# Feed-forward first pass: blocks 4 to 10 of the gate/up product moved to split float32r operands, low halves formed by accumulating DMA

A Trainium2 kernel in raw Bass, reviewed for correctness before it was run.

## The reference

~~~python
import numpy as np
import jax
import jax.numpy as jnp
def _softmax(x, axis=-1):
    return jax.nn.softmax(x, axis=axis)
def _gelu(x):
    return jax.nn.gelu(x, approximate=True)
def _silu(x):
    return jax.nn.silu(x)
def _sigmoid(x):
    return jax.nn.sigmoid(x)
def _layernorm(x, axis=-1, eps=1e-05):
    m = jnp.mean(x, axis=axis, keepdims=True)
    v = jnp.var(x, axis=axis, keepdims=True)
    return (x - m) / jnp.sqrt(v + eps)
def _scatter_add(tgt, idx, src, axis=0):
    return tgt.at[idx].add(src)
def _segment_sum(src, seg, n):
    return jax.ops.segment_sum(src, seg, n)
kernel_name = 'mk_audio_tower_d1_tok_audfeat2048_r4_aa2db9'
def setup_inputs(seed: int=0):
    np.random.seed(seed)
    _w = jnp.asarray
    def _rec_inputs():
        import jax
        import jax.numpy as jnp
        _rk = jax.random.key(seed)
        x = -0.000520686 + 1.00062 * jax.random.normal(jax.random.fold_in(_rk, 1), (64, 750, 1), jnp.float32)
        return x
    x = _rec_inputs()
    def _L0_tok_setup():
        import jax, jax.numpy as jnp
        import numpy as np
        PATCH_LEN = 128
        D_MODEL = 512
        BATCH = 128
        SEQ_LEN = 4096
        FEATURES = 1
        key = jax.random.key(seed)
        k1, k2, k3 = jax.random.split(key, 3)
        x = jax.random.normal(k1, (BATCH, SEQ_LEN, FEATURES), dtype=jnp.float32)
        W = jax.random.normal(k2, (D_MODEL, PATCH_LEN), dtype=jnp.float32) * (1.0 / np.sqrt(PATCH_LEN))
        b = jax.random.normal(k3, (D_MODEL,), dtype=jnp.float32) * 0.01
        return {'x': x, 'W': W, 'b': b}
    _L0_tok_all = _L0_tok_setup()
    _L0_tok_in = {k: v for k, v in _L0_tok_all.items() if k in ('W', 'b')}
    del _L0_tok_all
    def _L0_attn_setup():
        import jax, jax.numpy as jnp
        import numpy as np
        import math
        NUM_HEADS = 16
        HEAVY_RATIO = 0.1
        RECENT_RATIO = 0.1
        ROPE_THETA = 10000.0
        def _rotate_half(x):
            d = x.shape[-1]
            return jnp.concatenate([-x[..., d // 2:], x[..., :d // 2]], axis=-1)
        def _rope(q, k, seq_len, head_dim, dtype):
            inv_freq = 1.0 / ROPE_THETA ** (jnp.arange(0, head_dim, 2, dtype=jnp.float32) / head_dim)
            pos = jnp.arange(seq_len, dtype=jnp.float32)
            freqs = pos[:, None] * inv_freq[None, :]
            emb = jnp.concatenate([freqs, freqs], axis=-1)
            cos = jnp.cos(emb).astype(dtype)[None, None]
            sin = jnp.sin(emb).astype(dtype)[None, None]
            q = q * cos + _rotate_half(q) * sin
            k = k * cos + _rotate_half(k) * sin
            return (q, k)
        key = jax.random.key(seed)
        ks = jax.random.split(key, 5)
        b, s, h = (1, 512, 512)
        return {'hidden_states': jax.random.normal(ks[0], (b, s, h), dtype=jnp.float32), 'Wq': jax.random.normal(ks[1], (h, h), dtype=jnp.float32) * 0.02, 'Wk': jax.random.normal(ks[2], (h, h), dtype=jnp.float32) * 0.02, 'Wv': jax.random.normal(ks[3], (h, h), dtype=jnp.float32) * 0.02, 'Wo': jax.random.normal(ks[4], (h, h), dtype=jnp.float32) * 0.02}
    _L0_attn_all = _L0_attn_setup()
    _L0_attn_in = {k: v for k, v in _L0_attn_all.items() if k in ('Wq', 'Wk', 'Wv', 'Wo')}
    del _L0_attn_all
    def _L0_ffn_setup():
        import jax, jax.numpy as jnp
        import numpy as np
        HIDDEN = 512
        INTER = 2048
        BATCH, LOCAL_SEQ = (2, 1024)
        key = jax.random.key(seed)
        k1, k2, k3 = jax.random.split(key, 3)
        h_shard = jax.random.normal(k1, (BATCH, LOCAL_SEQ, HIDDEN), dtype=jnp.float32)
        w_gate_up = jax.random.normal(k2, (2 * INTER, HIDDEN), dtype=jnp.float32) * 0.02
        w_down = jax.random.normal(k3, (HIDDEN, INTER), dtype=jnp.float32) * 0.02
        return {'h_shard': h_shard, 'w_gate_up': w_gate_up, 'w_down': w_down}
    _L0_ffn_all = _L0_ffn_setup()
    _L0_ffn_in = {k: v for k, v in _L0_ffn_all.items() if k in ('w_gate_up', 'w_down')}
    del _L0_ffn_all
    return {'x': x, 'L0_tok_W': _L0_tok_in['W'], 'L0_tok_b': _L0_tok_in['b'], 'L0_attn_Wq': _L0_attn_in['Wq'], 'L0_attn_Wk': _L0_attn_in['Wk'], 'L0_attn_Wv': _L0_attn_in['Wv'], 'L0_attn_Wo': _L0_attn_in['Wo'], 'L0_ffn_w_gate_up': _L0_ffn_in['w_gate_up'], 'L0_ffn_w_down': _L0_ffn_in['w_down']}
def reference(x, L0_tok_W, L0_tok_b, L0_attn_Wq, L0_attn_Wk, L0_attn_Wv, L0_attn_Wo, L0_ffn_w_gate_up, L0_ffn_w_down):
    import jax
    import jax.numpy as jnp
    def _L0_tok_ref(x, W, b):
        import jax, jax.numpy as jnp
        import numpy as np
        PATCH_LEN = 128
        D_MODEL = 512
        BATCH = 128
        SEQ_LEN = 4096
        FEATURES = 1
        B, S, F = x.shape
        P = PATCH_LEN
        stride = P // 2
        starts = jnp.arange(0, S - P + 1, stride)
        idx = starts[:, None] + jnp.arange(P)
        patches = x[:, idx, :].reshape(B, starts.shape[0], P * F)
        patches = patches[:, :, :P]
        return jnp.einsum('bnp,dp->bnd', patches, W) + b
    def _L0_attn_ref(hidden_states, Wq, Wk, Wv, Wo):
        import jax, jax.numpy as jnp
        import numpy as np
        import math
        NUM_HEADS = 16
        HEAVY_RATIO = 0.1
        RECENT_RATIO = 0.1
        ROPE_THETA = 10000.0
        def _rotate_half(x):
            d = x.shape[-1]
            return jnp.concatenate([-x[..., d // 2:], x[..., :d // 2]], axis=-1)
        def _rope(q, k, seq_len, head_dim, dtype):
            inv_freq = 1.0 / ROPE_THETA ** (jnp.arange(0, head_dim, 2, dtype=jnp.float32) / head_dim)
            pos = jnp.arange(seq_len, dtype=jnp.float32)
            freqs = pos[:, None] * inv_freq[None, :]
            emb = jnp.concatenate([freqs, freqs], axis=-1)
            cos = jnp.cos(emb).astype(dtype)[None, None]
            sin = jnp.sin(emb).astype(dtype)[None, None]
            q = q * cos + _rotate_half(q) * sin
            k = k * cos + _rotate_half(k) * sin
            return (q, k)
        b, s, hidden = hidden_states.shape
        H = NUM_HEADS
        d = hidden // H
        def proj(W):
            return (hidden_states @ W.T).reshape(b, s, H, d).transpose(0, 2, 1, 3)
        q, k, v = (proj(Wq), proj(Wk), proj(Wv))
        q, k = _rope(q, k, s, d, hidden_states.dtype)
        scores = jnp.einsum('bhqd,bhkd->bhqk', q, k) / math.sqrt(d)
        neg = jnp.finfo(scores.dtype).min
        i = jnp.arange(s)[:, None]
        j = jnp.arange(s)[None, :]
        causal = jnp.where(j <= i, jnp.array(0.0, scores.dtype), neg)
        scores = jnp.maximum(scores + causal, neg)
        heavy_budget = int(HEAVY_RATIO * s)
        recent_budget = int(RECENT_RATIO * s)
        tmp_attn = jax.nn.softmax(scores.astype(jnp.float32), axis=-1).astype(scores.dtype)
        tmp_sum = jnp.sum(tmp_attn, axis=-2)
        _, topk_idx = jax.lax.top_k(tmp_sum, heavy_budget)
        heavy_mask = jnp.any(topk_idx[..., :, None] == jnp.arange(s)[None, None, None, :], axis=-2)
        band = jnp.abs(i - j) <= recent_budget
        mask = heavy_mask[:, :, None, :] | band[None, None]
        scores = jnp.where(mask, scores, neg)
        probs = jax.nn.softmax(scores.astype(jnp.float32), axis=-1).astype(q.dtype)
        attn = jnp.einsum('bhqk,bhkd->bhqd', probs, v)
        attn = attn.transpose(0, 2, 1, 3).reshape(b, s, hidden)
        return attn @ Wo.T
    def _L0_ffn_ref(h_shard, w_gate_up, w_down):
        import jax, jax.numpy as jnp
        import numpy as np
        HIDDEN = 512
        INTER = 2048
        BATCH, LOCAL_SEQ = (2, 1024)
        batch, local_seq, hidden = h_shard.shape
        gate_up = jnp.einsum('bsh,oh->bso', h_shard, w_gate_up)
        gate, up = jnp.split(gate_up, 2, axis=-1)
        h = jax.nn.silu(gate) * up
        out = jnp.einsum('bsi,hi->bsh', h, w_down)
        return out
    h = _L0_tok_ref(x, L0_tok_W, L0_tok_b)
    h = h + _L0_attn_ref(_layernorm(h, axis=-1), L0_attn_Wq, L0_attn_Wk, L0_attn_Wv, L0_attn_Wo)
    h = h + _L0_ffn_ref(_layernorm(h, axis=-1), L0_ffn_w_gate_up, L0_ffn_w_down)
    return h
_drawn_inputs = setup_inputs
def setup_inputs(seed=0):
    import zlib
    import numpy as np
    out = dict(_drawn_inputs(seed))
    spreads = {}
    factors = {'L0_tok_b': 5.564, 'L0_attn_Wq': 3.09, 'L0_attn_Wk': 3.075}
    for name, (base, spread) in spreads.items():
        noise = np.random.default_rng([zlib.crc32(name.encode()), seed]).standard_normal(out[name].shape)
        drawn = base * np.exp(spread * noise) if base else spread * noise
        out[name] = jnp.asarray(drawn.astype(out[name].dtype))
    for name, factor in factors.items():
        out[name] = (out[name] * factor).astype(out[name].dtype)
    return out
~~~

## The kernel before

This version passed the check below.

Parts that the change does not touch are left out, as marked.

~~~python
from contextlib import ExitStack
import concourse.bass as bass
from concourse import mybir
F32 = mybir.dt.float32
F32R = mybir.dt.float32r
ALU = mybir.AluOpType
ACT = mybir.ActivationFunctionType
AX_X = mybir.AxisListType.X
P = 128
B, SEQ = 64, 750
PATCH, STRIDE = 128, 64
NPOS = len(range(0, SEQ - PATCH + 1, STRIDE))
TOK = NPOS * B
NT = TOK // P
D, H, HD = 512, 16, 32
KT = D // P
NG, GB, NQ = 2, 32, 4
HQ = H // NQ
DH = HQ * HD
INTER = 2048
NB = INTER // P
FW = 2 * KT * P + D
BR = 32
EPS = 1e-5
BIG = 3.4028234663852886e38
CUTS = {"ident": P, "cos": NPOS * HD, "sin": NPOS * HD, "band": NPOS * NPOS, "rank": NPOS, "batch": P, "quad": NQ,
        "causal": NPOS * NPOS, "quarter": P, "low": 1, "sign": 1, "place": 9 * HQ * NPOS}
CONSTS = sum(CUTS.values())
QUADRANTS = [[(0, n) for n in range(0, 4)], [(0, n) for n in range(4, 8)],
             [(g, n) for g in range(2) for n in (8, 9)],
             [(1, n) for n in range(0, 4)], [(1, n) for n in range(4, 8)]]
PARTS = [(0, 4), (4, 8), (8, 10)]
PROJECT = [(x, g, n) for g in range(NG) for x in "kqv" for n in range(len(PARTS))]
ROTATE = [item for item in PROJECT if item[0] != "v" and item[1] == 0]
DRAIN = [item for item in PROJECT if item not in ROTATE]
CHUNKS = [(0, 7), (7, 9)]
TURN = [(x, n) for n in range(len(PARTS)) for x in "kq"]
NORMS = [(0, t) for t in range(NT)] + [(1, t) for t in (1, 0, 2, 4, 3)]
LN2 = {t: n for n, (ln, t) in enumerate(NORMS) if ln == 1}
WHOLE = 2
UNITS = [(0, 1, (0, 4), (7, 6, 5, 4)), (0, 0, (0, 4), (3, 2, 1, 0)), (0, 2, (0, 2), (9, 8)),
         (1, 2, (2, 4), (9, 8)), (1, 4, (0, 4), (7, 6, 5, 4)), (1, 3, (0, 4), (3, 2, 1, 0))]
VALUES = [(unit[0], i) for unit in UNITS for i in unit[3]]
WO = [1, 0, 2, 4, 3]
POOL_SCORES = [(1, 5), (1, 7)]
POOL_VALUES = [(0, 9), (0, 8), (1, 8), (1, 7), (1, 4)]
SOFTMAX = [(0, 0, (0, 7)), (0, 0, (7, 10)), (0, 1, (0, 8)), (0, 1, (8, 10)),
           (1, 0, (0, 10)), (1, 1, (0, 10))]
MASKED = [step for step in SOFTMAX if step[1] == 1]
MEAN_BANK, FOLD_BANK, BIAS_BANK, EMBED_BANK, SCALE_BANK = 7, 0, 7, [4, 5, 6, 1, 2], [5, 4]
PROJECT_BANK = [1, 2, 4, 3, 5, 6, 4, 1, 6, 0, 3, 2, 5, 4, 1, 6, 7, 0]
CHUNK_BANK, SCORE_BANK = [1, 3], [2, 5]
UNIT_BANK = [5, 2, 2, 3, 4, 2]
WO_BANK = {1: 3, 0: 1, 2: 7, 4: 3, 3: 7}
LN2_BANK = {1: 3, 0: 4, 2: 4, 4: 2, 3: 3}
A, Z = 0, 1
FIRST, TILES = (0, 2), (2, 3)
GATE = (((5, 0), (6, 0)), ((5, 0), (7, 0)))
UP = (((5, 2 * P), (6, 2 * P)), ((6, 0), (0, 0)))
DOWN = ((0, 1), (2, 3, 4))
SLOTS = 4
NS = 5
S0 = NB - NS
def slot_of(g, i):
    return next((t, q) for t, tile in enumerate(QUADRANTS) for q, item in enumerate(tile) if item == (g, i))
def part_of(i):
    return next(n for n, (a, b) in enumerate(PARTS) if a <= i < b)
def columns(unit):
    _, t, (a, b), _ = UNITS[unit]
    return slice(P * t + GB * a, P * t + GB * b)
def audio_tower(nc, patches, w_tok, w_dims, b_tok, w_k, w_q, w_v, w_o, w_ffn, consts, out):
    ctx = ExitStack()
    with ctx:
        def sb(name, shape, dt=F32, stack=ctx):
            return stack.enter_context(nc.sbuf_tensor(name, shape, dt))
        def sem(name):
            return ctx.enter_context(nc.semaphore(name))
        def f32(ap):
            return ap.bitcast(F32)
        ps = ctx.enter_context(nc.psum_tensor("ps", [P, 8, 512], F32))
        const = sb("const", [P, CONSTS])
        at, cut = 0, {}
        for name, width in CUTS.items():
            cut[name] = const[:, at:at + width]
            at += width
        stage = sb("stage", [P, 4, 2048])
        wo = sb("wo", [P, KT, D])
        whole_mem = ExitStack()
# ... lines 89 to 116 left out
        early_mem.close()
        wgu = sb("wgu", [P, 2, 2, 2 * KT * P], F32R)
        wd = sb("wd", [P, 2, 2, D], F32R)
        hT = sb("hT", [P, 2, 2, 3 * P], F32R)
        ob = sb("ob", [P, 3, D])
        silu = sb("silu", [P, 2, 3 * P])
        apart = sb("apart", [P, NT, NQ])
        scale = sb("scale", [P, NG, NPOS])
        tcos, tsin = (sb(n, [P, NG, NPOS, HD]) for n in ("tcos", "tsin"))
        by_cos, by_sin = (sb(n, [P, 2, 4 * DH]) for n in ("by_cos", "by_sin"))
# ... lines 127 to 132 left out
        xs = sb("xs", [P, 2, KT, 2 * P], F32R)
        dma_pat, dma_tok, dma_dims, dma_bias, dma_const = (sem(n) for n in ("dma_pat", "dma_tok", "dma_dims", "dma_bias", "dma_const"))
        dma_stage = [sem(f"dma_stage{n}") for n in range(4)]
        dma_out, dma_wo = sem("dma_out"), sem("dma_wo")
        share_set, average_set, quarter_set, neghalf_set = (sem(n) for n in ("share_set", "average_set", "quarter_set", "neghalf_set"))
        bias_high, bias_low = sem("bias_high"), sem("bias_low")
        mean_mm, centred_set = sem("mean_mm"), sem("centred_set")
        tok_mm, h_sb, ln_mv, ln_var, ln_pow, xn_ready = (sem(n) for n in ("tok_mm", "h_sb", "ln_mv", "ln_var", "ln_pow", "xn_ready"))
        apart_set, scale_mm, scale_sb = sem("apart_set"), sem("scale_mm"), sem("scale_sb")
        fold_mm, fold_sb, fold_bias_mm, fold_bias_hi, fold_bias_read, fold_bias_set = (
            sem(n) for n in ("fold_mm", "fold_sb", "fold_bias_mm", "fold_bias_hi", "fold_bias_read", "fold_bias_set"))
        product_set, chunk_mm, chunk_sb, place_mm, placed = (
            sem(n) for n in ("product_set", "chunk_mm", "chunk_sb", "place_mm", "placed"))
        xnT_mm, xT_hi, xT_lo = sem("xnT_mm"), sem("xT_hi"), sem("xT_lo")
        project_mm, rot_read, key_sum, query_sum, drained, turned = (
            sem(n) for n in ("project_mm", "rot_read", "key_sum", "query_sum", "drained", "turned"))
        score_pool, score_sum = sem("score_pool"), sem("score_sum")
        exp_in, exp_out = sem("exp_in"), sem("exp_out")
        probs, pv_dve, pv_pool, pv_mm = sem("probs"), sem("pv_dve"), sem("pv_pool"), sem("pv_mm")
        attn_sb, wo_mm = sem("attn_sb"), sem("wo_mm")
        gu_mm, silu_done, gu_prod, down_mm, out_sb = (
            [sem(f"{n}_{p}") for p in "ab"] for n in ("gu_mm", "silu_done", "gu_prod", "down_mm", "out_sb"))
        wgu_hi, wgu_lo, wd_hi, wd_lo, hT_hi, hT_lo = (sem(n) for n in ("wgu_hi", "wgu_lo", "wd_hi", "wd_lo", "hT_hi", "hT_lo"))
        dve_step, xf_sb, xs_hi, xs_lo = (sem(n) for n in ("dve_step", "xf_sb", "xs_hi", "xs_lo"))
        def repeated(ap, dim, n):
            ap = ap.unsqueeze(dim)
            return ap.broadcast_to([n if d == dim else size for d, size in enumerate(ap.shape)])
        def mm3(pe, dst, lhs, rhs, first, last):
            for n, (a, b) in enumerate(((0, 0), (0, 1), (1, 0))):
                ins = pe.matmul(dst, lhs[a], rhs[b], start=first and n == 0, stop=last and n == 2)
            return ins
        def rotated(eng, g, i):
            n = part_of(i) + 1
            if g:
                eng.wait_ge(turned, 2 * n)
            else:
                eng.wait_ge(key_sum, n)
                eng.wait_ge(query_sum, n)
        def values_arrived(eng, g):
            eng.wait_ge(drained, 1 + DRAIN.index(("v", g, len(PARTS) - 1)))
        def products(i):
            return prod[:, i * (i + 1) // 2:(i + 1) * (i + 2) // 2]
        def key_products(eng, g, i):
# ... lines 176 to 182 left out
        def value_number(item):
            return sum((k in POOL_VALUES) == (item in POOL_VALUES) for k in VALUES[:VALUES.index(item) + 1])
        def stage_count(p, i, slot):
            before = (slot < SLOTS - 1) + p * NB // SLOTS
            return i * (16 // SLOTS) + (16 * (before + 1) - slot * (16 // SLOTS))
        def store(eng, t, q, buffer):
            g, i = QUADRANTS[t][q]
# ... lines 190 to 192 left out
        def _(sp):
# ... lines 194 to 196 left out
            sp.dma_start(dims[:, :, :].rearrange("p k n -> p (k n)"), w_dims).then_inc(dma_dims, 16)
            sp.dma_start(stage[:, 0, :], w_k).then_inc(dma_stage[0], 16)
            sp.dma_start(const[:, :], consts).then_inc(dma_const, 16)
            sp.dma_start(stage[:, 1, :], w_q).then_inc(dma_stage[1], 16)
            sp.dma_start(stage[:, 2, :], w_v).then_inc(dma_stage[2], 16)
            sp.dma_start(wo[:, :, :].rearrange("p k n -> p (k n)"), w_o).then_inc(dma_wo, 16)
            def block_load(i):
                slot = i % SLOTS
                sp.dma_start(stage[:, slot, 0:FW], w_ffn[i]).then_inc(dma_stage[slot], 16)
            def tile_out(p, u, quarters):
                sp.wait_ge(out_sb[p], u + 1)
# ... lines 208 to 213 left out
            for i in range(NB):
                sp.wait_ge(down_mm[A], i + 1 if i < NB - 1 else NB - 1 + TILES[A])
                block_load((i + SLOTS) % NB)
            for u in range(TILES[A]):
                tile_out(A, u, range(NQ))
            with sp.Fori(0, NB // SLOTS - 1) as n:
                for u in range(SLOTS):
                    sp.wait_ge(wgu_lo, SLOTS * n + (NS + u + 1))
                    sp.wait_ge(wd_lo, SLOTS * n + (NS + u + 1))
                    sp.dma_start(stage[:, u, 0:FW], w_ffn[bass.ds(SLOTS * n + (SLOTS + u), 1)].rearrange("o p n -> (o p) n"))\
                      .then_inc(dma_stage[u], 16)
            for u in range(TILES[Z]):
# ... lines 226 to 228 left out
        def _(pool):
            def low(dst, src, hi, done):
                pool.tensor_tensor(dst, src, f32(hi), ALU.subtract).then_inc(done, 1)
            def power(n):
                t = NORMS[n][1]
                pool.wait_ge(ln_var, n + 1)
                pool.tensor_tensor(rs0[:, t], var[:, t], neghalf[:, :], ALU.pow).then_inc(ln_pow, 1)
            def key_add(n):
                pool.wait_ge(rot_read, n + 1)
                a, b = PARTS[n]
                pool.tensor_tensor(k_all[:, 0, a:b].rearrange("p i n -> p (i n)"), by_cos[:, n % 2, 0:DH * (b - a)],
                                   by_sin[:, n % 2, 0:DH * (b - a)], ALU.add).then_inc(key_sum, 1)
            def scores(g, i):
                rotated(pool, g, i)
                key_products(pool, g, i).then_inc(score_pool, 1)
            def values(g, i):
                pool.wait_ge(probs, 1 + [m[0] == g and i in range(*m[2]) for m in MASKED].index(True))
                values_arrived(pool, g)
                value_products(pool, g, i).then_inc(pv_pool, 1)
            def lo_down(i, ring, slot):
                pool.wait_ge(wd_hi, i + (NS + 1))
                low(wd[:, ring, 1], stage[:, slot, 2 * KT * P:FW], wd[:, ring, 0], wd_lo)
            pool.memset(neghalf[:, :], -0.5).then_inc(neghalf_set, 1)
            pool.wait_ge(neghalf_set, 1)
            pool.wait_ge(neghalf_set, 1)
            for n in range(3):
                power(n)
            key_add(0)
            key_add(1)
            key_add(2)
            power(3)
            power(4)
            power(LN2[1])
            power(LN2[0])
            pool.wait_ge(turned, 2)
            values(0, 9)
            values(0, 8)
            scores(1, 5)
            scores(1, 7)
            values(1, 8)
            values(1, 7)
            values(1, 4)
            power(LN2[2])
            power(LN2[4])
            power(LN2[3])
            with pool.Fori(0, NB // SLOTS) as n:
                for u in range(SLOTS):
                    lo_down(SLOTS * n + u, u % 2, u)
        @block.scalar
        def _(act):
            def split_hi(dst, src, done):
                act.activation(dst, src, ACT.Copy).then_inc(done, 1)
            def embedded(t):
                act.wait_ge(tok_mm, t + 1)
                act.activation(h[:, t], ps[:, EMBED_BANK[t], :], ACT.Copy).then_inc(h_sb, 1)
            def folded(x):
                act.wait_ge(fold_mm, x + 1)
                act.activation(fold[:, x], ps[:, FOLD_BANK, :], ACT.Copy).then_inc(fold_sb, 1)
            def folded_bias(x):
                act.wait_ge(fold_bias_mm, x + 1)
                bank = ps[:, BIAS_BANK, 0:DH]
                split_hi(fold_hi[:, x], bank, fold_bias_hi)
                act.activation(fold_part[:, x], bank, ACT.Copy, scale=cut["low"]).then_inc(fold_bias_read, 1)
            def chunk_out(n):
                a, b = CHUNKS[n]
                rows = HQ * (b * (b + 1) - a * (a + 1)) // 2
                act.wait_ge(chunk_mm, n + 1)
                act.activation(sums[0:rows, n], ps[0:rows, CHUNK_BANK[n], 0:P], ACT.Copy).then_inc(chunk_sb, 1)
            def drain(item):
                x, g, n = item
# ... lines 299 to 302 left out
                if x == "v":
                    act.wait_ge(scale_sb, g + 1)
                    for i in range(a, b):
                        last = act.activation(v_all[:, g, i], src[:, DH * (i - a):DH * (i - a + 1)], ACT.Copy, scale=scale[:, g, i:i + 1])
                else:
                    dst = {"k": k_all, "q": q_all}[x]
                    last = act.activation(dst[:, g, a:b].rearrange("p i n -> p (i n)"), src[:, 0:DH * (b - a)], ACT.Copy)
                last.then_inc(drained, 1)
            def hi_xT(n):
# ... lines 312 to 315 left out
            def exponential(n):
                part = slice(*SOFTMAX[n][2])
                act.wait_ge(exp_in, n + 1)
                act.activation(pr[:, part], pr[:, part], ACT.Exp).then_inc(exp_out, 1)
            def hi_attn(u):
                act.wait_ge(pv_mm, VALUES.index((UNITS[u][0], UNITS[u][3][-1])) + 1)
                a, b = UNITS[u][2]
                split_hi(attn[:, :, columns(u)],
                         ps[:, UNIT_BANK[u], :].rearrange("p (k n) -> p k n", k=KT)[:, :, GB * a:GB * b], attn_sb)
            def whole_tokens(t):
                act.wait_ge(xnT_mm, LN2[t] + 1 - NT)
                split_hi(xf[:, :, P * t:P * (t + 1)], ps[:, LN2_BANK[t], :].rearrange("p (k n) -> p k n", k=KT), xf_sb)
            def hi_gu(i, ring, slot):
                act.wait_ge(dma_stage[slot], stage_count(Z, i, slot))
                split_hi(wgu[:, ring, 0], stage[:, slot, 0:2 * KT * P], wgu_hi)
            def hi_whole():
                act.wait_ge(xf_sb, 2)
                split_hi(xs[:, 0], xf, xs_hi)
            def hi_weights(i):
                slot, ring = i % SLOTS, i % 2
                act.wait_ge(dma_stage[slot], stage_count(A, i, slot))
                if i >= S0 + 2:
                    act.wait_ge(gu_mm[A], 2 * (i - 1))
                split_hi(wgu[:, ring, 0], stage[:, slot, 0:2 * KT * P], wgu_hi)
                if i >= S0 + 2:
                    act.wait_ge(down_mm[A], i - 1)
                hi_down(i, ring, slot)
            def hi_down(i, ring, slot):
                split_hi(wd[:, ring, 0], stage[:, slot, 2 * KT * P:FW], wd_hi)
            act.wait_ge(dma_bias, 16)
            split_hi(bias_hi[:, :], bias_raw[:, :], bias_high)
            for t in range(3):
                embedded(t)
            act.wait_ge(dma_const, 16)
            split_hi(quarter[:, :], cut["quarter"], quarter_set)
            folded(0)
            folded_bias(0)
            folded(1)
            folded_bias(1)
            embedded(3)
            embedded(4)
# ... lines 357 to 369 left out
            act.activation(warm[:, :], neghalf[:, :], ACT.Silu)
            hi_attn(0)
            hi_attn(1)
            whole_tokens(1)
            drain(("v", 1, 0))
# ... lines 375 to 377 left out
            def silu_gate(p, i, ring):
                (gate, at) = GATE[p][ring]
                act.wait_ge(gu_mm[p], 2 * i + (2 if p == A else 1))
                act.activation(silu[:, ring, 0:P * TILES[p]], ps[:, gate, at:at + P * TILES[p]], ACT.Silu).then_inc(silu_done[p], 1)
            def first_pass(i):
                silu_gate(A, i, i % 2)
                if i >= S0:
                    act.wait_ge(gu_prod[A], i + 1)
                    split_hi(hT[:, i % 2, 0, 0:2 * P], gu[:, i % 2, 0:2 * P], hT_hi)
            def second_pass(i, u, first=False, next_gu=True, next_down=True):
                ring = u % 2
                silu_gate(Z, i, ring)
                if next_gu:
                    act.wait_ge(gu_mm[Z], 2 * i + 2)
                    act.wait_ge(wgu_lo, i + (NS + 1))
                    hi_gu(i + 2, ring, (u + 2) % SLOTS)
                act.wait_ge(gu_prod[Z], i + 1)
                if not first:
                    act.wait_ge(down_mm[Z], i - 1)
                split_hi(hT[:, ring, 0], gu[:, ring], hT_hi)
                if next_down:
                    if not (isinstance(i, int) and i < 1):
                        act.wait_ge(down_mm[Z], i)
                        act.wait_ge(wd_lo, i + NS)
                    hi_down(i + 1, 1 - ring, (u + 1) % SLOTS)
            for i in range(4):
                first_pass(i)
            hi_attn(2)
            for i in range(4, 7):
                first_pass(i)
            exponential(4)
            for i in range(7, 9):
                first_pass(i)
            exponential(5)
            hi_whole()
            for i in range(9, 12):
                if i + 1 >= S0:
                    hi_weights(i + 1)
                first_pass(i)
            hi_attn(3)
            hi_attn(4)
            hi_weights(13)
            first_pass(12)
            hi_attn(5)
            hi_xT(LN2[2])
            hi_weights(14)
            first_pass(13)
            hi_xT(LN2[4])
            hi_weights(15)
            first_pass(14)
            hi_gu(0, 0, 0)
            hi_xT(LN2[3])
            first_pass(15)
            act.wait_ge(down_mm[A], NB - 1)
            hi_down(0, 0, 0)
            hi_gu(1, 1, 1)
            act.wait_ge(down_mm[A], NB - 1 + TILES[A])
            second_pass(0, 0, first=True)
            second_pass(1, 1, first=True)
            with act.Fori(0, NB // SLOTS - 1) as n:
                for u in range(SLOTS):
                    second_pass(SLOTS * n + (u + 2), (u + 2) % SLOTS)
            second_pass(NB - 2, 2, next_gu=False)
            second_pass(NB - 1, 3, next_gu=False, next_down=False)
# ... lines 442 to 446 left out
        def _(dve):
# ... lines 448 to 452 left out
            def statistics(n):
                ln, t = NORMS[n]
                if ln == 0:
                    dve.wait_ge(h_sb, t + 1)
                else:
                    dve.wait_ge(wo_mm, WO.index(t) + 1)
                    step(dve.tensor_tensor(h[:, t], ps[:, WO_BANK[t], :], h[:, t], ALU.add))
                step(dve.bn_stats(stats[:, t], h[:, t]))
                dve.bn_aggr(mv[:, t], stats[:, t]).then_inc(ln_mv, 1)
                dve.wait_ge(ln_mv, n + 1)
                dve.tensor_scalar(var[:, t], mv[:, t, 1:2], EPS, None, ALU.add).then_inc(ln_var, 1)
                dve.wait_ge(ln_var, n + 1)
                step(dve.tensor_scalar(half[:, t], var[:, t], -0.5, None, ALU.mult))
            def inverse_root(n):
                t = NORMS[n][1]
                dve.wait_ge(ln_pow, n + 1)
                step(dve.tensor_scalar(rs1[:, t], half[:, t], rs0[:, t], rs0[:, t], ALU.mult, ALU.mult))
                step(dve.tensor_scalar(rstd[:, t], rs1[:, t], 1.5, rs0[:, t], ALU.add, ALU.mult))
            def normalise(n):
                inverse_root(n)
# ... lines 473 to 486 left out
            def bias_join(x):
                dve.wait_ge(fold_bias_hi, x + 1)
                dve.wait_ge(fold_bias_read, x + 1)
                dve.scalar_tensor_tensor(fold_bias[:, x], f32(fold_hi[:, x]), cut["sign"], fold_part[:, x], ALU.mult, ALU.add)\
                   .then_inc(fold_bias_set, 1)
            def tables(g):
                dve.wait_ge(scale_mm, g + 1)
                dve.tensor_copy(scale[:, g], ps[:, SCALE_BANK[g], 0:NPOS]).then_inc(scale_sb, 1)
                dve.wait_ge(scale_sb, g + 1)
                for table, angle in ((tcos, "cos"), (tsin, "sin")):
# ... lines 497 to 510 left out
            def rotate(x, n):
# ... lines 512 to 520 left out
                if x == "q":
                    dve.wait_ge(rot_read, m + 1)
                    dve.tensor_tensor(q_all[:, 0, a:b].rearrange("p i n -> p (i n)"), by[0], by[1], ALU.add).then_inc(query_sum, 1)
            def turn(x, n):
                m = TURN.index((x, n))
# ... lines 526 to 531 left out
                step(last)
                dve.tensor_tensor(raw, by[0], by[1], ALU.add).then_inc(turned, 1)
            def scores(g, i):
                if (g, i) in POOL_SCORES:
# ... lines 536 to 588 left out
            def mask(part):
# ... lines 590 to 592 left out
                step(dve.tensor_tensor(rows(sm, part), rows(sm, part), rows(keep, part), ALU.min))
            def values(g, *queries):
                values_arrived(dve, g)
                for i in queries:
# ... lines 597 to 643 left out
            softmax_out(2)
            values(0, 7, 6, 5, 4, 3, 2, 1, 0)
            softmax_out(3)
            statistics(3)
# ... lines 648 to 655 left out
            turn("k", 0)
            def lo_gu(i, ring, slot):
                dve.wait_ge(wgu_hi, i + (NS + 1))
                dve.tensor_tensor(wgu[:, ring, 1], stage[:, slot, 0:2 * KT * P], f32(wgu[:, ring, 0]), ALU.subtract)\
                   .then_inc(wgu_lo, 1)
            def up_product(p, i, ring):
                cols = slice(0, P * TILES[p])
                (up, at) = UP[p][ring]
                if p == A and i >= 2:
                    dve.wait_ge(down_mm[A], i - 1)
                dve.wait_ge(gu_mm[p], 2 * i + 2)
                dve.wait_ge(silu_done[p], i + 1)
                dve.tensor_tensor(gu[:, ring, cols], silu[:, ring, cols], ps[:, up, at:at + P * TILES[p]], ALU.mult)\
                   .then_inc(gu_prod[p], 1)
            def low_whole():
                dve.wait_ge(xs_hi, 1)
                dve.tensor_tensor(xs[:, 1], xf, f32(xs[:, 0]), ALU.subtract).then_inc(xs_lo, 1)
            def low_weights(i):
                slot, ring = i % SLOTS, i % 2
                lo_gu(i - NB, ring, slot)
                dve.wait_ge(wd_hi, i - S0 + 1)
                dve.tensor_tensor(wd[:, ring, 1], stage[:, slot, 2 * KT * P:FW], f32(wd[:, ring, 0]), ALU.subtract).then_inc(wd_lo, 1)
            def low_units(i):
                dve.wait_ge(hT_hi, i - S0 + 1)
                dve.tensor_tensor(hT[:, i % 2, 1, 0:2 * P], gu[:, i % 2, 0:2 * P], f32(hT[:, i % 2, 0, 0:2 * P]), ALU.subtract)\
                   .then_inc(hT_lo, 1)
            def first_pass(i):
                up_product(A, i, i % 2)
            def second_pass(i, u, next_gu=True):
                ring = u % 2
                up_product(Z, i, ring)
                dve.wait_ge(hT_hi, i + (NS + 1))
                dve.tensor_tensor(hT[:, ring, 1], gu[:, ring], f32(hT[:, ring, 0]), ALU.subtract).then_inc(hT_lo, 1)
                if next_gu:
                    lo_gu(i + 2, ring, (u + 2) % SLOTS)
            def tile_sum(p, u):
                dve.wait_ge(down_mm[p], NB + u)
                if p == Z and u < TILES[A]:
                    dve.wait_ge(dma_out, 16 * NQ * TILES[A])
                dve.tensor_tensor(ob[:, u], ps[:, DOWN[p][u], :], h[:, FIRST[p] + u], ALU.add).then_inc(out_sb[p], 1)
            first_pass(0)
            turn("q", 0)
            first_pass(1)
            turn("k", 1)
            scores(1, 0)
            scores(1, 1)
            first_pass(2)
            scores(1, 2)
            scores(1, 3)
            turn("q", 1)
            first_pass(3)
            scores(1, 4)
            scores(1, 5)
            scores(1, 6)
            first_pass(4)
            turn("k", 2)
            turn("q", 2)
            scores(1, 7)
            first_pass(5)
            scores(1, 8)
            first_pass(6)
            scores(1, 9)
            softmax_in(4)
            first_pass(7)
            softmax_out(4)
            heavy_keys()
            first_pass(8)
            softmax_in(5)
            first_pass(9)
            softmax_out(5)
            values(1, 9)
            low_whole()
            low_weights(11)
            first_pass(10)
            values(1, 6, 5)
            low_weights(12)
            first_pass(11)
            low_units(11)
            values(1, 3, 2, 1, 0)
            low_weights(13)
            first_pass(12)
            low_units(12)
            statistics(LN2[2])
            normalise(LN2[2])
            low_weights(14)
            statistics(LN2[4])
            first_pass(13)
            low_units(13)
            low(LN2[2])
            normalise(LN2[4])
            low_weights(15)
            statistics(LN2[3])
            first_pass(14)
            low_units(14)
            low(LN2[4])
            normalise(LN2[3])
            lo_gu(0, 0, 0)
# ... lines 753 to 759 left out
            second_pass(1, 1)
            with dve.Fori(0, NB // SLOTS - 1) as n:
                for u in range(SLOTS):
                    second_pass(SLOTS * n + (u + 2), (u + 2) % SLOTS)
            second_pass(NB - 2, 2, next_gu=False)
            second_pass(NB - 1, 3, next_gu=False)
# ... lines 766 to 768 left out
        def _(pe):
# ... lines 770 to 776 left out
            def embed(t, last):
                read_out(*last)
                embed_tokens(t)
                embed_bias(t)
            def read_out(stage, n):
                if stage == "embedding":
                    pe.wait_ge(h_sb, n + 1)
                if stage == "fold":
                    pe.wait_ge(fold_sb, n + 1)
                if stage == "fold bias":
                    pe.wait_ge(fold_bias_read, n + 1)
                if stage == "scale":
                    pe.wait_ge(scale_sb, n + 1)
                if stage == "projection":
                    if n in ROTATE:
                        pe.wait_ge(rot_read, ROTATE.index(n) + 1)
                    else:
                        pe.wait_ge(drained, DRAIN.index(n) + 1)
                if stage == "chunk":
                    pe.wait_ge(chunk_sb, n + 1)
                if stage == "scores":
                    pe.wait_ge(placed, n + 1)
                if stage == "unit":
                    pe.wait_ge(attn_sb, n + 1)
                if stage == "wo":
                    pe.wait_ge(ln_mv, LN2[n] + 1)
                if stage == "norm":
                    pe.wait_ge(xT_lo, n + 1 - NT - WHOLE)
            def average_dims():
# ... lines 806 to 809 left out
            def fold_weight(x):
                pe.wait_ge(dma_stage[x], 16)
                for k in range(KT):
                    ins = pe.matmul(ps[:, FOLD_BANK, :], centred[:, k, 0:P], stage[:, x, D * k:D * (k + 1)], start=k == 0, stop=k == KT - 1)
                ins.then_inc(fold_mm, 1)
                if x:
# ... lines 816 to 855 left out
            def spread_scale(g):
                for at, cols in ((0, apart[:, 0:3]),) if g == 0 else ((0, apart[:, 3:5]), (8, apart[:, 2, 2:4])):
                    if len(cols.shape) == 3:
                        cols = cols.rearrange("p t q -> p (t q)")
# ... lines 860 to 868 left out
            def value_sums(u, last):
                g, t, (a, b), queries = UNITS[u]
                read_out(*last)
                for i in queries:
                    pe.wait_ge(pv_pool if (g, i) in POOL_VALUES else pv_dve, value_number((g, i)))
                    dst = ps[:, UNIT_BANK[u], :].rearrange("p (k q b) -> p k q b", k=KT, q=NQ)[:, :, QUADRANTS[t].index((g, i))]
                    for j in range(i + 1):
# ... lines 876 to 905 left out
            project(("q", 0, 0), ("fold", 0))
            project(("q", 0, 1), ("scale", 0))
            project(("q", 0, 2), ("embedding", 2))
            embed(3, ("projection", ("k", 0, 0)))
# ... lines 910 to 917 left out
            project(("v", 0, 1), ("chunk", 0))
            project(("v", 0, 2), ("projection", ("q", 0, 2)))
            project(("k", 1, 0), ("fold", 2))
            project(("k", 1, 1), ("chunk", 1))
            project(("k", 1, 2), ("scores", 0))
            project(("q", 1, 0), ("scores", 1))
            project(("q", 1, 1), ("projection", ("v", 0, 0)))
            project(("q", 1, 2), ("projection", ("v", 0, 1)))
            project(("v", 1, 0), ("projection", ("v", 0, 2)))
            project(("v", 1, 1), ("fold bias", 2))
            project(("v", 1, 2), ("projection", ("k", 1, 0)))
            value_sums(0, ("projection", ("q", 1, 0)))
            value_sums(1, ("projection", ("k", 1, 2)))
            project_out(1, 1, ("projection", ("k", 1, 1)))
            project_out(0, 2, ("projection", ("q", 1, 2)))
            def gate_up_whole(i, *tiles):
                slot, ring = i % SLOTS, i % 2
                a, b = P * tiles[0], P * tiles[-1] + P
                if i >= S0:
                    pe.wait_ge(xs_lo, 1)
                    pe.wait_ge(wgu_lo, i - S0 + 1)
                    for up, (bank, at) in enumerate((GATE[A][ring], UP[A][ring])):
                        for k in range(KT):
                            w = D * up + P * k
                            ins = mm3(pe, ps[:, bank, at + a:at + b], [wgu[:, ring, n, w:w + P] for n in range(2)],
                                      [xs[:, n, k] for n in range(2)], k == 0, k == KT - 1)
                        ins.then_inc(gu_mm[A], 1)
                    return
                pe.wait_ge(dma_stage[slot], stage_count(A, i, slot))
                for bank, at in (GATE[A][ring], UP[A][ring]):
                    for k in range(KT):
                        w = D * (at > 0) + P * k
                        ins = pe.matmul(ps[:, bank, at + a:at + b], stage[:, slot, w:w + P], xf[:, k, a:b],
                                        start=k == 0, stop=k == KT - 1)
                    if 0 in tiles:
                        ins.then_inc(gu_mm[A], 1)
            def down_whole(i):
                last = i == NB - 1
                if i >= S0:
                    pe.wait_ge(hT_lo, i - S0 + 1)
                    pe.wait_ge(wd_lo, i - S0 + 1)
                else:
                    pe.wait_ge(gu_prod[A], i + 1)
                for u in range(TILES[A]):
                    if i >= S0:
                        ins = mm3(pe, ps[:, DOWN[A][u], :], [hT[:, i % 2, n, P * u:P * (u + 1)] for n in range(2)],
                                  [wd[:, i % 2, n] for n in range(2)], False, last)
                    else:
                        ins = pe.matmul(ps[:, DOWN[A][u], :], gu[:, i % 2, P * u:P * (u + 1)], stage[:, i % SLOTS, 2 * KT * P:FW],
                                        start=i == 0, stop=False)
                    if last:
# ... lines 969 to 975 left out
            def gate_up(i, ring):
                pe.wait_ge(wgu_lo, i + (NS + 1))
                for up, (bank, col) in enumerate((GATE[Z][ring], UP[Z][ring])):
                    if up and isinstance(i, int) and i == 1:
                        pe.wait_ge(out_sb[A], 1)
                    for k in range(KT):
                        w = D * up + P * k
                        ins = mm3(pe, ps[:, bank, col:col + P * TILES[Z]], [wgu[:, ring, a, w:w + P] for a in range(2)],
                                  [xT[:, a, k, P * FIRST[Z]:TOK] for a in range(2)], k == 0, k == KT - 1)
                    ins.then_inc(gu_mm[Z], 1)
            def down(i, ring, first=False, last=False):
                pe.wait_ge(hT_lo, i + (NS + 1))
# ... lines 988 to 1002 left out
            gate_up_whole(1, 1)
            transposes(LN2[0], ("scale", 1))
            pe.wait_ge(xf_sb, 2)
            gate_up_whole(0, 0)
# ... lines 1007 to 1044 left out
def lay_out(x, L0_tok_W, L0_tok_b, L0_attn_Wq, L0_attn_Wk, L0_attn_Wv, L0_attn_Wo, L0_ffn_w_gate_up, L0_ffn_w_down):
# ... lines 1046 to 1066 left out
    tables = {"ident": np.eye(P), "cos": np.tile((cos * root).reshape(-1), (P, 1)), "sin": np.tile((sin * root).reshape(-1), (P, 1)),
              "band": np.tile(band, (P, 1)), "rank": np.tile(NPOS - pos, (P, 1)),
              "batch": lane[:, None] % GB == lane[None, :] % GB, "quad": lane[:, None] // GB == np.arange(NQ)[None, :],
              "causal": np.tile(np.where(pos[None, :] <= pos[:, None], BIG, -BIG).reshape(-1), (P, 1)),
# ... lines 1071 to 1084 left out
def kernel(**inputs):
# ... lines 1086 to 1090 left out
    args = [nc.dram_tensor(n, a.shape, F32, kind="ExternalInput").ap() for n, a in arrays.items()]
    out = nc.dram_tensor("out", (B, NPOS, D), F32, kind="ExternalOutput").ap()
# ... lines 1093 to 1096 left out
~~~

## The change

The first feed-forward pass runs its gate/up matmuls for blocks 4 to 10 as three float32r products instead of one fp32 product. ScalarE writes the rounded weights into `wgu[:, ring, 0]` and their negation into `wgu[:, ring, 1]`. A DMA issued from GpSimd then adds the fp32 weights onto the negation, leaving the low half without VectorE work. The token split (`hi_whole`, `low_whole`) moves earlier, and the ScalarE and VectorE sequences are rearranged around the new steps.

~~~diff
--- before.py
+++ after.py
@@ -60,8 +60,9 @@
 DOWN = ((0, 1), (2, 3, 4))
 SLOTS = 4
 NS = 5
 S0 = NB - NS
+S1 = 4
 def slot_of(g, i):
     return next((t, q) for t, tile in enumerate(QUADRANTS) for q, item in enumerate(tile) if item == (g, i))
 def part_of(i):
     return next(n for n, (a, b) in enumerate(PARTS) if a <= i < b)
@@ -153,8 +154,9 @@
         gu_mm, silu_done, gu_prod, down_mm, out_sb = (
             [sem(f"{n}_{p}") for p in "ab"] for n in ("gu_mm", "silu_done", "gu_prod", "down_mm", "out_sb"))
         wgu_hi, wgu_lo, wd_hi, wd_lo, hT_hi, hT_lo = (sem(n) for n in ("wgu_hi", "wgu_lo", "wd_hi", "wd_lo", "hT_hi", "hT_lo"))
         dve_step, xf_sb, xs_hi, xs_lo = (sem(n) for n in ("dve_step", "xf_sb", "xs_hi", "xs_lo"))
+        minus_set, low_sum = sem("minus_set"), sem("low_sum")
         def repeated(ap, dim, n):
             ap = ap.unsqueeze(dim)
             return ap.broadcast_to([n if d == dim else size for d, size in enumerate(ap.shape)])
         def mm3(pe, dst, lhs, rhs, first, last):
@@ -244,8 +246,11 @@
             def values(g, i):
                 pool.wait_ge(probs, 1 + [m[0] == g and i in range(*m[2]) for m in MASKED].index(True))
                 values_arrived(pool, g)
                 value_products(pool, g, i).then_inc(pv_pool, 1)
+            def low_weights(i):
+                pool.wait_ge(minus_set, i - S1 + 1)
+                pool.dma_start(wgu[:, i % 2, 1], stage[:, i % SLOTS, 0:2 * KT * P], accum_op=ALU.add).then_inc(low_sum, 16)
             def lo_down(i, ring, slot):
                 pool.wait_ge(wd_hi, i + (NS + 1))
                 low(wd[:, ring, 1], stage[:, slot, 2 * KT * P:FW], wd[:, ring, 0], wd_lo)
             pool.memset(neghalf[:, :], -0.5).then_inc(neghalf_set, 1)
@@ -262,10 +267,14 @@
             power(LN2[0])
             pool.wait_ge(turned, 2)
             values(0, 9)
             values(0, 8)
+            low_weights(4)
             scores(1, 5)
+            low_weights(5)
             scores(1, 7)
+            for i in range(6, S0):
+                low_weights(i)
             values(1, 8)
             values(1, 7)
             values(1, 4)
             power(LN2[2])
@@ -330,13 +339,19 @@
                 split_hi(wgu[:, ring, 0], stage[:, slot, 0:2 * KT * P], wgu_hi)
             def hi_whole():
                 act.wait_ge(xf_sb, 2)
                 split_hi(xs[:, 0], xf, xs_hi)
+            def minus_weights(i):
+                slot, ring = i % SLOTS, i % 2
+                act.wait_ge(dma_stage[slot], stage_count(A, i, slot))
+                if i >= S1 + 2:
+                    act.wait_ge(gu_mm[A], 2 * (i - 1))
+                act.activation(wgu[:, ring, 1], stage[:, slot, 0:2 * KT * P], ACT.Copy, scale=-1.0)
+                act.activation(wgu[:, ring, 0], stage[:, slot, 0:2 * KT * P], ACT.Copy).then_inc(minus_set, 1)
             def hi_weights(i):
                 slot, ring = i % SLOTS, i % 2
                 act.wait_ge(dma_stage[slot], stage_count(A, i, slot))
-                if i >= S0 + 2:
-                    act.wait_ge(gu_mm[A], 2 * (i - 1))
+                act.wait_ge(gu_mm[A], 2 * (i - 1))
                 split_hi(wgu[:, ring, 0], stage[:, slot, 0:2 * KT * P], wgu_hi)
                 if i >= S0 + 2:
                     act.wait_ge(down_mm[A], i - 1)
                 hi_down(i, ring, slot)
@@ -399,22 +414,28 @@
                     if not (isinstance(i, int) and i < 1):
                         act.wait_ge(down_mm[Z], i)
                         act.wait_ge(wd_lo, i + NS)
                     hi_down(i + 1, 1 - ring, (u + 1) % SLOTS)
-            for i in range(4):
+            first_pass(0)
+            hi_whole()
+            first_pass(1)
+            first_pass(2)
+            minus_weights(4)
+            first_pass(3)
+            minus_weights(5)
+            hi_attn(2)
+            for i in range(4, 8):
                 first_pass(i)
-            hi_attn(2)
-            for i in range(4, 7):
-                first_pass(i)
+                minus_weights(i + 2)
             exponential(4)
-            for i in range(7, 9):
-                first_pass(i)
+            first_pass(8)
+            minus_weights(10)
+            first_pass(9)
+            hi_weights(11)
+            first_pass(10)
             exponential(5)
-            hi_whole()
-            for i in range(9, 12):
-                if i + 1 >= S0:
-                    hi_weights(i + 1)
-                first_pass(i)
+            hi_weights(12)
+            first_pass(11)
             hi_attn(3)
             hi_attn(4)
             hi_weights(13)
             first_pass(12)
@@ -701,37 +722,37 @@
             scores(1, 1)
             first_pass(2)
             scores(1, 2)
             scores(1, 3)
+            low_whole()
             turn("q", 1)
             first_pass(3)
             scores(1, 4)
             scores(1, 5)
+            first_pass(4)
             scores(1, 6)
-            first_pass(4)
             turn("k", 2)
+            first_pass(5)
             turn("q", 2)
             scores(1, 7)
-            first_pass(5)
+            first_pass(6)
             scores(1, 8)
-            first_pass(6)
+            first_pass(7)
             scores(1, 9)
             softmax_in(4)
-            first_pass(7)
+            first_pass(8)
             softmax_out(4)
             heavy_keys()
-            first_pass(8)
+            first_pass(9)
             softmax_in(5)
-            first_pass(9)
+            first_pass(10)
+            low_weights(11)
             softmax_out(5)
             values(1, 9)
-            low_whole()
-            low_weights(11)
-            first_pass(10)
-            values(1, 6, 5)
             low_weights(12)
             first_pass(11)
             low_units(11)
+            values(1, 6, 5)
             values(1, 3, 2, 1, 0)
             low_weights(13)
             first_pass(12)
             low_units(12)
@@ -932,11 +953,14 @@
             project_out(0, 2, ("projection", ("q", 1, 2)))
             def gate_up_whole(i, *tiles):
                 slot, ring = i % SLOTS, i % 2
                 a, b = P * tiles[0], P * tiles[-1] + P
-                if i >= S0:
+                if i >= S1:
                     pe.wait_ge(xs_lo, 1)
-                    pe.wait_ge(wgu_lo, i - S0 + 1)
+                    if i >= S0:
+                        pe.wait_ge(wgu_lo, i - S0 + 1)
+                    else:
+                        pe.wait_ge(low_sum, 16 * (i - S1 + 1))
                     for up, (bank, at) in enumerate((GATE[A][ring], UP[A][ring])):
                         for k in range(KT):
                             w = D * up + P * k
                             ins = mm3(pe, ps[:, bank, at + a:at + b], [wgu[:, ring, n, w:w + P] for n in range(2)],
~~~

## The check

The check is the build for the chip, then a run in the instruction-level simulator with its race detector on. The run must end, and the outputs must be finite and agree with the reference within bounds. The ways it can end:

A. it passes
B. a data race: two accesses to the same memory (SBUF, PSUM or DRAM) that nothing orders, a PSUM bank conflict among them
C. a semaphore race: a wait that different increments can meet, or an increment or clear that is not ordered with a wait and can change what the wait sees
D. deadlock or hang: instructions wait on each other for ever, whether the build finds the cycle, the simulator stops, or the run times out
E. NaN or inf turns up in an output or on the way
F. wrong values: finite, but they differ from the reference by more than the check allows
G. a read of memory that was never written or still holds another tile's data, or an access out of bounds
H. the build refuses the kernel: no space, an operand or instruction that the hardware rules do not allow, or a check of the builder such as low-precision accumulation
I. the chip stops the program with an error

## The review, before the run

**Completion of the accumulating DMAs (least trusted).** All seven DMAs increment one semaphore: `accum_op=ALU.add).then_inc(low_sum, 16)`. PE waits with `pe.wait_ge(low_sum, 16 * (i - S1 + 1))`. This is sound only if DMA i+1 cannot increment before DMA i has finished.

- DMA 4 needs `minus_set >= 1` and DMA 5 needs `minus_set >= 2`.
- `minus_weights(5)` waits only for its stage load, because `if i >= S1 + 2` skips the `gu_mm` wait for blocks 4 and 5.
- Between the two DMAs Pool runs `scores(1, 5)`, which waits for `turned >= 4`. VectorE reaches that before `first_pass(3)`, so it does not depend on `gate_up_whole(4)`.
- Nothing therefore orders DMA 5 after completion of DMA 4. The wait for 16 in `gate_up_whole(4)` can be met by DMA 5, or by a mixture of both.

The steady state is the same. `minus_weights(i)` waits for `gu_mm[A] >= 2 * (i - 1)`, meaning `gate_up_whole(i - 2)` is done. That covers DMA i-2 but not DMA i-1. At block 9 the wait is for 96, while DMA 10 may already be in flight.

The Trainium skill, "DMA: Bandwidth & Descriptors", says that two DMAs in flight on one semaphore can satisfy a wait before the earlier has landed. It asks for one semaphore per slot in flight. `dma_stage` already follows that with one semaphore per slot. A `low_sum` per ring would close this, since `gate_up_whole(i - 2)` precedes DMA i.

**wgu reuse.** For i >= 6 ScalarE overwrites a ring only after `gate_up_whole(i - 2)`. `hi_weights(11)` now waits for `gu_mm >= 20`, so block 9 has been read. The WAR side is safe, apart from its reliance on `low_sum` for the DMA writes.

**minus_set.** Only the second activation increments it. ScalarE increments in order, as with `last.then_inc(drained, 1)`. One writer and one waiter, seven increments and seven waits: safe.

**stage.** The DMA reads slot `i % SLOTS`. The reload waits for `down_mm[A] >= i + 1`, which follows the gate/up product in PE order. Safe if `low_sum` is.

**xs.** `hi_whole` waits for `xf_sb >= 2`, `low_whole` waits for `xs_hi`, and PE waits for `xs_lo`. These are ordered. `xs` and `wgu` are now written much earlier, and some allocations around `early_mem` and `whole_mem` are not shown. An overlap with a still-live buffer cannot be ruled out from the visible lines.

**Deadlock.** Pool blocks in `low_weights(10)` until `exponential(4)` and `first_pass(8)` are done on ScalarE. Both Pool score products that `softmax_in(4)` needs precede that point. `gate_up_whole(6)` needs `minus_weights(6)`, which follows `hi_attn(2)`. `value_sums(2)` should already precede `down_whole(4)`, hence block 6. `values(1, 6, 5)` now comes after `first_pass(11)`; if PE runs `value_sums(4)` before `gate_up_whole(11)`, that is a cycle. The PE order is not shown, and ScalarE already placed `hi_attn(4)` after `first_pass(11)`, so this is unlikely.

**DMA legality.** Destination float32r with source float32 is a cast plus an accumulate. The same skill page permits each from GpSimd, but does not state the combination. Shapes match at [128, 1024], and the row of 1024 elements is below the 2048-element limit it gives for the add unit.

**Numerics.** Negation commutes with rounding, so `stage - hi` is the proper low half. Three products match the blocks already on this path.

Chances: A 18%, B 10%, C 48%, D 6%, E 1%, F 3%, G 1%, H 12%, I 1%.

Forecast: C

## The result

The version failed with a semaphore race.

~~~text
SemaphoreRace: Pool (I-207) increments semaphore 179:low_sum from 16 to 32 and is not ordered after PE (I-2038)'s wait for it >= 16, which can be met by Pool (I-202) (incremented it to 16) and also by this update: on hardware the wait may pass after either.
~~~

## The repair

A later version passed the same check. Against the failing version:

~~~diff
--- before.py
+++ after.py
@@ -149,19 +149,19 @@
             sem(n) for n in ("project_mm", "rot_read", "key_sum", "query_sum", "drained", "turned"))
         score_pool, score_sum = sem("score_pool"), sem("score_sum")
         exp_in, exp_out = sem("exp_in"), sem("exp_out")
         probs, pv_dve, pv_pool, pv_mm = sem("probs"), sem("pv_dve"), sem("pv_pool"), sem("pv_mm")
         attn_sb, wo_mm = sem("attn_sb"), sem("wo_mm")
         gu_mm, silu_done, gu_prod, down_mm, out_sb = (
             [sem(f"{n}_{p}") for p in "ab"] for n in ("gu_mm", "silu_done", "gu_prod", "down_mm", "out_sb"))
         wgu_hi, wgu_lo, wd_hi, wd_lo, hT_hi, hT_lo = (sem(n) for n in ("wgu_hi", "wgu_lo", "wd_hi", "wd_lo", "hT_hi", "hT_lo"))
         dve_step, xf_sb, xs_hi, xs_lo = (sem(n) for n in ("dve_step", "xf_sb", "xs_hi", "xs_lo"))
-        minus_set, low_sum = sem("minus_set"), sem("low_sum")
+        minus_set, low_sum = sem("minus_set"), [sem(f"low_sum{n}") for n in range(2)]
         def repeated(ap, dim, n):
             ap = ap.unsqueeze(dim)
             return ap.broadcast_to([n if d == dim else size for d, size in enumerate(ap.shape)])
         def mm3(pe, dst, lhs, rhs, first, last):
             for n, (a, b) in enumerate(((0, 0), (0, 1), (1, 0))):
                 ins = pe.matmul(dst, lhs[a], rhs[b], start=first and n == 0, stop=last and n == 2)
             return ins
         def rotated(eng, g, i):
             n = part_of(i) + 1
@@ -243,19 +243,19 @@
             def scores(g, i):
                 rotated(pool, g, i)
                 key_products(pool, g, i).then_inc(score_pool, 1)
             def values(g, i):
                 pool.wait_ge(probs, 1 + [m[0] == g and i in range(*m[2]) for m in MASKED].index(True))
                 values_arrived(pool, g)
                 value_products(pool, g, i).then_inc(pv_pool, 1)
             def low_weights(i):
                 pool.wait_ge(minus_set, i - S1 + 1)
-                pool.dma_start(wgu[:, i % 2, 1], stage[:, i % SLOTS, 0:2 * KT * P], accum_op=ALU.add).then_inc(low_sum, 16)
+                pool.dma_start(wgu[:, i % 2, 1], stage[:, i % SLOTS, 0:2 * KT * P], accum_op=ALU.add).then_inc(low_sum[i % 2], 16)
             def lo_down(i, ring, slot):
                 pool.wait_ge(wd_hi, i + (NS + 1))
                 low(wd[:, ring, 1], stage[:, slot, 2 * KT * P:FW], wd[:, ring, 0], wd_lo)
             pool.memset(neghalf[:, :], -0.5).then_inc(neghalf_set, 1)
             pool.wait_ge(neghalf_set, 1)
             pool.wait_ge(neghalf_set, 1)
             for n in range(3):
                 power(n)
             key_add(0)
@@ -953,19 +953,19 @@
             project_out(0, 2, ("projection", ("q", 1, 2)))
             def gate_up_whole(i, *tiles):
                 slot, ring = i % SLOTS, i % 2
                 a, b = P * tiles[0], P * tiles[-1] + P
                 if i >= S1:
                     pe.wait_ge(xs_lo, 1)
                     if i >= S0:
                         pe.wait_ge(wgu_lo, i - S0 + 1)
                     else:
-                        pe.wait_ge(low_sum, 16 * (i - S1 + 1))
+                        pe.wait_ge(low_sum[i % 2], 16 * ((i - S1) // 2 + 1))
                     for up, (bank, at) in enumerate((GATE[A][ring], UP[A][ring])):
                         for k in range(KT):
                             w = D * up + P * k
                             ins = mm3(pe, ps[:, bank, at + a:at + b], [wgu[:, ring, n, w:w + P] for n in range(2)],
                                       [xs[:, n, k] for n in range(2)], k == 0, k == KT - 1)
                         ins.then_inc(gu_mm[A], 1)
                     return
                 pe.wait_ge(dma_stage[slot], stage_count(A, i, slot))
                 for bank, at in (GATE[A][ring], UP[A][ring]):
~~~

## Why

The fault lies in one semaphore shared by seven accumulating DMAs. `low_weights(i)` in the Pool sequence issues each DMA with `.then_inc(low_sum, 16)`, for blocks 4 to 10. PE then waits by a running total, `pe.wait_ge(low_sum, 16 * (i - S1 + 1))`. For block 4 that is a wait for 16 and for block 5 a wait for 32. Such a total identifies a particular DMA only if the next one cannot add to the count before that DMA has finished.

For DMAs 4 and 5 nothing ensures that. In Pool's code the order is `low_weights(4)`, `scores(1, 5)`, `low_weights(5)`.

- `low_weights(5)` waits for `minus_set >= 2`, set by `minus_weights(5)` on ScalarE. That function waits only for its stage load, because `if i >= S1 + 2` leaves out the `gu_mm` wait for blocks 4 and 5.
- On ScalarE it follows `first_pass(3)`, which waits for `gu_mm[A] >= 8`. That covers the gate/up products of blocks 0 to 3, not block 4.
- `scores(1, 5)` waits for `turned >= 4`. VectorE reaches that at `turn("q", 1)`, placed before its own `first_pass(3)`.
- The stage load of block 5 waits for `down_mm[A] >= 2`.

Nothing in the lines shown makes any of these depend on `gate_up_whole(4)` having passed its wait. By the formula, the only wait for 16 is block 4's. The message names the first increment (to 16) and the second (16 to 32), and says that the second is not ordered after this wait and can also meet it. The totals therefore identify them as DMAs 4 and 5.

By the lines shown, the same defect runs on through the later blocks. `minus_weights(6)` waits for `gu_mm[A] >= 10`, so block 4's product is done. DMA 6 is thus ordered after the wait for 16, but nothing shown orders it after block 5's wait for 32. In general DMA i is held behind `gate_up_whole(i - 2)`, while the shared count needs it held until DMA i-1 has finished, for example behind `gate_up_whole(i - 1)`. The tool printed only the first case.

The repair makes `low_sum` a list of two semaphores, increments `low_sum[i % 2]`, and waits on `low_sum[i % 2]` for `16 * ((i - S1) // 2 + 1)`. Ring 0 serves blocks 4, 6, 8 and 10 with totals 16, 32, 48 and 64. Ring 1 serves 5, 7 and 9 with 16, 32 and 48. The predecessor on each semaphore is now DMA i-2, and the wait that already protects the reuse of `wgu`, `act.wait_ge(gu_mm[A], 2 * (i - 1))`, places DMA i after `gate_up_whole(i - 2)`. That product came after its own wait for DMA i-2. So when PE waits for DMA i's total, earlier increments on that semaphore are complete and later ones cannot have started.

This cures the fault rather than silencing the check: each count now names one DMA. No ordering was added, and DMAs on different rings may still overlap. All three changed places are needed, and the repair contains nothing else. It also shows that the float32 to float32r accumulating DMA, the new order and the numerics are acceptable to the check, since they are unchanged in the passing version.

The evidence does not settle whether the failing run would have produced wrong values, or whether a data race on `wgu` would have been reported next.

## On a chip

Yes, it could do harm on a chip, depending on timing. The Trainium skill's page "DMA: Bandwidth & Descriptors" says that all 16 engines of a GpSimd-issued DMA each post +1, and that stale data was observed when two DMAs in flight shared a semaphore. By the code, PE would then multiply where `wgu[:, ring, 1]` still holds the negated rounded weights, which would nearly cancel the main product there; no chip run is shown.

## The review in hindsight

The review was right, and the step that decided it was asking what holds DMA 5 back. It quoted `if i >= S1 + 2`, saw that `minus_weights(5)` waits only for its load, and checked that `scores(1, 5)` needs `turned >= 4`, which comes before `first_pass(3)`. It concluded: "Nothing therefore orders DMA 5 after completion of DMA 4."

It also worked out the steady state, that `gu_mm[A] >= 2 * (i - 1)` covers DMA i-2 and not DMA i-1. Its suggestion, "A `low_sum` per ring would close this", is the repair that passed.

Its other suspicions (an allocation overlap, a cycle around `values(1, 6, 5)`, the legality of the DMA) were left open where lines are not shown or the skill page does not state the case, and each was weighted well below the semaphore race. The passing version keeps all of those pieces unchanged.

## What to carry to other kernels

When several DMAs increment one semaphore and a consumer waits for a running total, DMA by DMA, find for each DMA the wait that holds its issue back, and check that this wait comes after the previous DMA on that semaphore has finished, for example behind the consumer's wait for it. A guard that protects a double buffer orders DMA i only after the use of DMA i-2, so it supports one semaphore per buffer and not one for the stream. Check the first trips separately, since they often skip the guard altogether.
